# Per-slot scratch column for the Pool engine's gating instruction ahead of the row gathers in a GNN attention layer

A Trainium2 kernel in raw Bass, reviewed for correctness before it was run.

## The reference

~~~python
import numpy as np
import jax
import jax.numpy as jnp
def _softmax(x, axis=-1):
    return jax.nn.softmax(x, axis=axis)
def _gelu(x):
    return jax.nn.gelu(x, approximate=True)
def _silu(x):
    return jax.nn.silu(x)
def _sigmoid(x):
    return jax.nn.sigmoid(x)
def _layernorm(x, axis=-1, eps=1e-05):
    m = jnp.mean(x, axis=axis, keepdims=True)
    v = jnp.var(x, axis=axis, keepdims=True)
    return (x - m) / jnp.sqrt(v + eps)
def _scatter_add(tgt, idx, src, axis=0):
    return tgt.at[idx].add(src)
def _segment_sum(src, seg, n):
    return jax.ops.segment_sum(src, seg, n)
kernel_name = 'mk_gnn_resnorm_d1_gnn_r8_120e50'
def setup_inputs(seed: int=0):
    np.random.seed(seed)
    _w = jnp.asarray
    def _rec_inputs():
        import jax
        import jax.numpy as jnp
        _gk = jax.random.key(seed)
        x = -0.000202 + 1 * jax.random.normal(jax.random.fold_in(_gk, 1), (6250, 128), jnp.float32)
        src = jax.random.randint(jax.random.fold_in(_gk, 2), (100000,), 0, 6250, jnp.int32)
        dst = jnp.minimum((6250 * jax.random.uniform(jax.random.fold_in(_gk, 3), (100000,)) ** 2.0).astype(jnp.int32), 49999)
        _o = jnp.argsort(dst, stable=True)
        src = src[_o]
        dst = dst[_o]
        edge_attr_128 = -8.16379e-05 + 0.999858 * jax.random.normal(jax.random.fold_in(_gk, 12), (100000, 128), jnp.float32)
        return (x, src, dst, edge_attr_128)
    x, src, dst, edge_attr_128 = _rec_inputs()
    def _L0_gnn_setup():
        import jax, jax.numpy as jnp
        import numpy as np
        N, E, D = (6250, 100000, 128)
        SLOPE = 0.2
        key = jax.random.key(seed)
        ks = jax.random.split(key, 8)
        x = jax.random.normal(ks[0], (N, D), dtype=jnp.float32)
        alpha = jax.random.normal(ks[1], (E, D), dtype=jnp.float32)
        Wl = jax.random.normal(ks[2], (D, D), dtype=jnp.float32) / np.sqrt(D).astype(np.float32)
        bl = jax.random.normal(ks[3], (D,), dtype=jnp.float32) * 0.01
        Wr = jax.random.normal(ks[4], (D, D), dtype=jnp.float32) / np.sqrt(D).astype(np.float32)
        br = jax.random.normal(ks[5], (D,), dtype=jnp.float32) * 0.01
        src = jax.random.randint(ks[6], (E,), 0, N, dtype=jnp.int64)
        dst = jax.random.randint(ks[7], (E,), 0, N, dtype=jnp.int64)
        return {'x': x, 'alpha': alpha, 'Wl': Wl, 'bl': bl, 'Wr': Wr, 'br': br, 'src': src, 'dst': dst}
    _L0_gnn_all = _L0_gnn_setup()
    _L0_gnn_in = {k: v for k, v in _L0_gnn_all.items() if k in ('Wl', 'bl', 'Wr', 'br')}
    del _L0_gnn_all
    return {'x': x, 'src': src, 'dst': dst, 'edge_attr_128': edge_attr_128, 'L0_gnn_Wl': _L0_gnn_in['Wl'], 'L0_gnn_bl': _L0_gnn_in['bl'], 'L0_gnn_Wr': _L0_gnn_in['Wr'], 'L0_gnn_br': _L0_gnn_in['br']}
def reference(x, src, dst, edge_attr_128, L0_gnn_Wl, L0_gnn_bl, L0_gnn_Wr, L0_gnn_br):
    import jax
    import jax.numpy as jnp
    def _L0_gnn_ref(x, alpha, Wl, bl, Wr, br, src, dst):
        import jax, jax.numpy as jnp
        import numpy as np
        N, E, D = (6250, 100000, 128)
        SLOPE = 0.2
        n_nodes = x.shape[0]
        hl = x @ Wl.T + bl
        hr = x @ Wr.T + br
        s = (jnp.take(hl, src, axis=0) + jnp.take(hr, dst, axis=0)) * alpha
        s = jnp.where(s >= 0, s, SLOPE * s)
        smax = jax.ops.segment_max(s, dst, num_segments=n_nodes)
        e = jnp.exp(s - jnp.take(smax, dst, axis=0))
        denom = jax.ops.segment_sum(e, dst, num_segments=n_nodes)
        att = e / jnp.take(denom, dst, axis=0)
        msg = jnp.take(x, src, axis=0) * att
        return jax.ops.segment_sum(msg, dst, num_segments=n_nodes)
    x = _layernorm(x + _L0_gnn_ref(x, edge_attr_128, L0_gnn_Wl, L0_gnn_bl, L0_gnn_Wr, L0_gnn_br, src, dst), axis=-1)
    return x
_drawn_inputs = setup_inputs
def setup_inputs(seed=0):
    import zlib
    import numpy as np
    out = dict(_drawn_inputs(seed))
    spreads = {}
    factors = {'L0_gnn_bl': 8.0, 'L0_gnn_br': 8.0}
    for name, (base, spread) in spreads.items():
        noise = np.random.default_rng([zlib.crc32(name.encode()), seed]).standard_normal(out[name].shape)
        drawn = base * np.exp(spread * noise) if base else spread * noise
        out[name] = jnp.asarray(drawn.astype(out[name].dtype))
    for name, factor in factors.items():
        out[name] = (out[name] * factor).astype(out[name].dtype)
    return out
~~~

## The kernel before

This version failed with a data race:

~~~text
RaceCondition: Single-core race (core 0)
WRITE(gate) without proper synchronization with prior op WRITE(gate) which is Pool instruction #21, but this WRITE is only synchronized with Pool instructions through #11.
Prior Instruction I-590 :  PL TensorTensor wait:S[field_in0]>=16 out=[dt.int32@gate_set:[[1, 128], [1, 1]]] in=[dt.int32@field_set:[[48, 128], [1, 1]], dt.int32@field_set:[[48, 128], [1, 1]]] op=AluOpType.add 
Current Instruction I-604 :  PL TensorTensor wait:S[field_in1]>=16 out=[dt.int32@gate_set:[[1, 128], [1, 1]]] in=[dt.int32@field_set+12:[[48, 128], [1, 1]], dt.int32@field_set+12:[[48, 128], [1, 1]]] op=AluOpType.add 
~~~

~~~python
def build_gnn_layer(nc, x, src, dst, edge_attr, w_left, b_left, w_right, b_right, out):
    from contextlib import ExitStack
    import concourse.bass as bass
    from concourse import mybir
    f32, i32, bf16 = mybir.dt.float32, mybir.dt.int32, mybir.dt.bfloat16
    ALU = mybir.AluOpType
    ACT = mybir.ActivationFunctionType
    P = 128
    N, D = x.shape
    E = src.shape[0]
    TILES = 4
    GE = TILES * P
    GROUPS = -(-E // GE)
    BLOCKS = -(-N // P)
    STEPS = GROUPS + BLOCKS - 1
    LAST_BASE = E - GE
    OVERLAP = GROUPS * GE - E
    ROWS_LAST = N - (BLOCKS - 1) * P
    SLOTS = 4
    BIG = 1.0e38
    SLOPE = 0.2
    EPS = 1.0e-5
    HP = GROUPS // 2
    HE = 2 * GE
    CH = 7
    assert GROUPS % 2 == 0 and BLOCKS % CH == 0 and HP <= P and D == P and STEPS % SLOTS == 0
    rows_dram = nc.dram_tensor("gather_rows", [BLOCKS * P, 2 * D], f32, kind="Internal").ap()
    field_dram = nc.dram_tensor("edge_fields", [GROUPS * P, 3 * TILES], i32, kind="Internal").ap()
    mask_dram = nc.dram_tensor("start_mask", [HP, HE], bf16, kind="Internal").ap()
    ctx = ExitStack()
    with ctx:
        def sb(name, shape, dt=f32):
            return ctx.enter_context(nc.sbuf_tensor(name, shape, dt))
        def pb(name, shape=(P, 512)):
            return ctx.enter_context(nc.psum_tensor(name, list(shape), f32))
        def sem(name):
            return ctx.enter_context(nc.semaphore(name))
        right_all = sb("right_all", [P, BLOCKS, D])
        max_all = sb("max_all", [P, BLOCKS, D])
        acc_all = sb("acc_all", [P, BLOCKS, 2, D])
        xh_all = acc_all[:, :, :, :].rearrange("p b c d -> p b (c d)")
        prep = max_all[:, :, :].rearrange("p b d -> p (b d)")
        fields = prep[0:HP, 0:3 * HE].bitcast(i32).rearrange("p (r f) -> p r f", f=3 * TILES)
        dst_int = prep[0:HP, 3 * HE:4 * HE].bitcast(i32)
        dst_f = prep[0:HP, 4 * HE:5 * HE]
        differs = prep[0:HP, 5 * HE:6 * HE]
        field = sb("field", [P, SLOTS, 3 * TILES], i32)
        attr = sb("attr", [P, SLOTS, TILES * D])
        mask = sb("mask", [P, SLOTS, GE], bf16)
        xg = sb("xg", [P, SLOTS, TILES, 2 * D])
        src_int = xg[0:HP, 0, :, :].rearrange("p i d -> p (i d)")[:, 0:HE].bitcast(i32)
        hits = xg[0:HP, 1, :, :].rearrange("p i d -> p (i d)")[:, 0:2 * 256]\
            .rearrange("p (c k) -> p c k", c=2)
        mask_prep = xg[0:HP, 2, :, :].rearrange("p i d -> p (i d)")[:, 0:HE // 2].bitcast(bf16)
        rel = sb("rel", [P, 2, TILES])
        gate = sb("gate", [P, 1], i32)
        below = sb("below", [P, TILES])
        above = sb("above", [P, TILES])
        off = sb("off", [P, 2, TILES])
        onehot = sb("onehot", [P, SLOTS, TILES, P])
        ends = sb("ends", [P, 2, TILES, P])
        onehotT = sb("onehotT", [P, 2, TILES * P])
        v = sb("v", [P, TILES * D])
        s = sb("s", [P, 2, TILES, D])
        F = sb("F", [P, GE])
        FE = sb("FE", [P, 2, TILES, D + 4])
        absent = sb("absent", [P, 1])
        max_new = sb("max_new", [P, D])
        delta = sb("delta", [P, D])
        factor = sb("factor", [P, 2, D])
        z = sb("z", [P, TILES, D])
        ex = sb("ex", [P, 2, TILES, 2, D])
        ident = sb("ident", [P, P])
        ones = sb("ones", [P, P])
        iota_i = sb("iota_i", [P, 256], i32)
        iota_f = sb("iota_f", [P, 256])
        iota_n = iota_f[:, 0:P]
        bias_row = sb("bias_row", [1, 2 * D])
        w_in = sb("w_in", [P, 2, D])
        wT = sb("wT", [P, 2 * D])
        xT = sb("xT", [P, 2, P])
        prev_dst = sb("prev_dst", [HP, 2], i32)
        prev_blk = sb("prev_blk", [HP, 2], i32)
        group_id = sb("group_id", [HP, 2], i32)
        first_step = sb("first_step", [HP, 2])
        blk_f = sb("blk_f", [HP, 2])
        gid_f = sb("gid_f", [HP, 2])
        group_f = sb("group_f", [P, STEPS])
        block_f = sb("block_f", [P, STEPS])
        base_f = sb("base_f", [P, STEPS])
        node0 = sb("node0", [P, STEPS])
        group_t = sb("group_t", [1, STEPS], i32)
        block_t = sb("block_t", [1, STEPS], i32)
        base_t = sb("base_t", [1, STEPS], i32)
        stats = sb("stats", [P, CH, 6])
        mv = sb("mv", [P, CH, 2])
        std = sb("std", [P, CH])
        rstd = sb("rstd", [P, CH])
        eps = sb("eps", [P, 1])
        ps_ohT, ps_u, ps_sT, ps_FE, ps_G, ps_M, ps_sum = (
            pb(n) for n in ("ps_ohT", "ps_u", "ps_sT", "ps_FE", "ps_G", "ps_M", "ps_sum"))
        ps_x = [ps_ohT, ps_u]
        ps_left = [ps_sT, ps_FE]
        ps_right = [ps_G, ps_M]
        c_set = sem("c_set"); c_iota = sem("c_iota"); c_id = sem("c_id")
        w_in_s = sem("w_in_s"); b_in_s = sem("b_in_s"); x_in = [sem(f"x_in{i}") for i in range(CH)]
        t_in = sem("t_in"); t_set = sem("t_set"); p_in = sem("p_in")
        wT_ps = sem("wT_ps"); wT_sb = sem("wT_sb")
        xT_ps = sem("xT_ps"); xT_sb = sem("xT_sb"); h_ps = sem("h_ps"); h_sb = sem("h_sb")
        r_sb = sem("r_sb")
        rows_out = sem("rows_out"); tables_out = sem("tables_out")
        dv = sem("dv")
        hits_ok = sem("hits_ok"); sched_ps = sem("sched_ps"); sched_ok = sem("sched_ok")
        tables_ok = sem("tables_ok"); state_ok = sem("state_ok"); acc_zero = sem("acc_zero")
        field_in = [sem(f"field_in{i}") for i in range(SLOTS)]
        attr_in = [sem(f"attr_in{i}") for i in range(SLOTS)]
        mask_in = [sem(f"mask_in{i}") for i in range(SLOTS)]
        rows_in = [sem(f"rows_in{i}") for i in range(SLOTS)]
        rel_ok = sem("rel_ok"); oh_ok = sem("oh_ok"); off_ok = sem("off_ok"); side_ok = sem("side_ok")
        ohT_ps = sem("ohT_ps"); ohT_sb = sem("ohT_sb"); ends_ok = sem("ends_ok")
        u_ps = sem("u_ps"); v_ok = sem("v_ok"); s_ok = sem("s_ok"); sT_ps = sem("sT_ps")
        F_ok = sem("F_ok"); FE_ps = sem("FE_ps"); FE_sb = sem("FE_sb"); G_ps = sem("G_ps")
        absent_ok = sem("absent_ok"); max_ok = sem("max_ok"); delta_ok = sem("delta_ok")
        state_up = sem("state_up")
        factor_ok = sem("factor_ok"); M_ps = sem("M_ps"); z_ok = sem("z_ok"); e_ok = sem("e_ok")
        msg_ok = sem("msg_ok"); sum_ps = sem("sum_ps"); scaled = sem("scaled"); acc_ok = sem("acc_ok")
        xf_in = [sem("xf_in0"), sem("xf_in1")]
        fin = sem("fin"); y_ok = sem("y_ok"); var_ok = sem("var_ok"); std_ok = sem("std_ok")
        out_s = [sem("out_s0"), sem("out_s1")]
        xf = [xg[:, c, :, :].rearrange("p i d -> p (i d)")[:, 0:CH * D]
              .rearrange("p (b d) -> p b d", b=CH) for c in range(2)]
        def steps(eng, body, after):
            tail = STEPS - SLOTS
            for k in range(-1, SLOTS):
                body(k, k % SLOTS)
            with eng.Fori(SLOTS, tail, SLOTS) as k0:
                for j in range(SLOTS):
                    body(k0 + j, j)
            for k in range(tail, STEPS + after):
                body(k, k % SLOTS)
        def has(k):
            return not isinstance(k, int) or 0 <= k < STEPS
        block = ctx.enter_context(nc.Block())
        @block.sync
        def _(sp):
            sp.dma_start(w_in[:, 0, :], w_left).then_inc(w_in_s, 16)
            sp.dma_start(w_in[:, 1, :], w_right).then_inc(w_in_s, 16)
            sp.dma_start(bias_row[0:1, 0:D], b_left.rearrange("(a n) -> a n", a=1)).then_inc(b_in_s, 16)
            sp.dma_start(bias_row[0:1, D:2 * D], b_right.rearrange("(a n) -> a n", a=1)).then_inc(b_in_s, 16)
            for c in range(CH):
                b0, b1 = c * CH, min((c + 1) * CH, BLOCKS - 1)
                if c == CH - 1:
                    sp.wait_ge(c_set, 1)
                    sp.dma_start(xh_all[0:ROWS_LAST, BLOCKS - 1, 0:D], x[(BLOCKS - 1) * P:N, :])\
                        .then_inc(x_in[c], 16)
                sp.dma_start(xh_all[:, b0:b1, 0:D],
                             x[b0 * P:b1 * P, :].rearrange("(b p) d -> p b d", p=P)).then_inc(x_in[c], 16)
            for c in range(CH):
                sp.wait_ge(h_sb, CH * (c + 1))
                sp.dma_start(rows_dram[c * CH * P:(c + 1) * CH * P, :].rearrange("(b p) d -> p b d", p=P),
                             xh_all[:, c * CH:(c + 1) * CH, :]).then_inc(rows_out, 16)
            sp.wait_ge(tables_out, 32)
            sp.wait_ge(sched_ok, 1)
            def loads(k, j):
                if isinstance(k, int) and k < 0 or not has(k):
                    return
                if not isinstance(k, int) or k >= SLOTS:
                    sp.wait_ge(msg_ok, k - SLOTS + 1)
                g = sp.value_load(group_t[0:1, bass.ds(k, 1)], min_val=0, max_val=GROUPS - 1)
                r = sp.value_load(base_t[0:1, bass.ds(k, 1)], min_val=0, max_val=LAST_BASE)
                sp.dma_start(field[:, j, :], field_dram[bass.ds(g * P, P), :]).then_inc(field_in[j], 16)
                sp.dma_start(attr[:, j, :],
                             edge_attr[bass.ds(r, GE), :].rearrange("(p i) d -> p (i d)", i=TILES))\
                    .then_inc(attr_in[j], 16)
                m = mask_dram.rearrange("p (h e) -> (p h) e", h=2)[bass.ds(g, 1), :]
                sp.dma_start(mask[:, j, :], m.broadcast_to([P, GE])).then_inc(mask_in[j], 16)
            steps(sp, loads, 0)
            for c in range(CH):
                b0, b1 = c * CH, min((c + 1) * CH, BLOCKS - 1)
                if c < 2:
                    sp.wait_ge(msg_ok, STEPS)
                else:
                    sp.wait_ge(out_s[c % 2], 16 * (c // 2))
                if c == CH - 1:
                    sp.dma_start(xf[c % 2][0:ROWS_LAST, CH - 1, :], x[(BLOCKS - 1) * P:N, :])\
                        .then_inc(xf_in[c % 2], 16)
                sp.dma_start(xf[c % 2][:, 0:b1 - b0, :],
                             x[b0 * P:b1 * P, :].rearrange("(b p) d -> p b d", p=P)).then_inc(xf_in[c % 2], 16)
        @block.gpsimd
        def _(pool):
            nc.gpsimd.memset(xh_all[:, BLOCKS - 1, :], 0.0).then_inc(c_set, 1)
            nc.gpsimd.iota(iota_i[:, :], [[1, 256]], base=0, channel_multiplier=0).then_inc(c_iota, 1)
            nc.gpsimd.iota(group_id[:, :], [[HP, 2]], base=0, channel_multiplier=1).then_inc(c_iota, 1)
            nc.gpsimd.memset(ident[:, :], 0.0).then_inc(c_id, 1)
            pool.wait_ge(c_id, 1)
            nc.gpsimd.affine_select(out=ident[:, :], in_=ident[:, :], compare_op=ALU.not_equal, fill=1.0,
                                    base=0, pattern=[[-1, P]], channel_multiplier=1).then_inc(c_id, 1)
            nc.gpsimd.memset(ones[:, :], 1.0).then_inc(c_id, 1)
            pool.wait_ge(t_set, 3)
            whole = (HP - 1) * HE
            for t, a in ((dst_int, dst), (src_int, src)):
                pool.dma_start(t[0:HP - 1, :], a[0:whole].rearrange("(p e) -> p e", e=HE)).then_inc(t_in, 16)
                for lo, hi, at in ((whole, whole + GE, 0), (whole + GE, E, GE + OVERLAP)):
                    pool.dma_start(t[HP - 1:HP, at:at + hi - lo],
                                   a[lo:hi].rearrange("(a e) -> a e", a=1)).then_inc(t_in, 16)
            ends_of = dst[0:(GROUPS - 1) * GE].rearrange("(g e) -> g e", e=GE)[:, GE - 1:GE]
            pool.dma_start(prev_dst[1:HP, 0:1], ends_of[0:HP - 1, :], allow_slow_non_contiguous=True).then_inc(p_in, 16)
            pool.dma_start(prev_dst[:, 1:2], ends_of[HP - 1:GROUPS - 1, :], allow_slow_non_contiguous=True).then_inc(p_in, 16)
            pool.wait_ge(rows_out, 16 * CH)
            nc.gpsimd.memset(xh_all[:, :, :], 0.0).then_inc(acc_zero, 1)
            def gathers(k, j):
                if isinstance(k, int) and k < 0 or not has(k):
                    return
                n = k // SLOTS if isinstance(k, int) else (k - j) // SLOTS
                pool.wait_ge(field_in[j], 16 * n + 16)
                if not isinstance(k, int) or k >= SLOTS:
                    pool.wait_ge(msg_ok, k - SLOTS + 1)
                nc.gpsimd.tensor_tensor(gate[:, :], field[:, j, 0:1], field[:, j, 0:1], ALU.add)
                for i in range(TILES):
                    pool.indirect_dma_start(
                        out=xg[:, j, i, :], out_offset=None, in_=rows_dram,
                        in_offset=bass.IndirectOffsetOnAxis(ap=field[:, j, i:i + 1], axis=0),
                    ).then_inc(rows_in[j], 16)
            steps(pool, gathers, 0)
        @block.tensor
        def _(pe):
            pe.wait_ge(c_id, 3)
            pe.wait_ge(w_in_s, 32)
            for h in range(2):
                nc.tensor.transpose(ps_G[:, h * D:(h + 1) * D], w_in[:, h, :], ident[:, :]).then_inc(wT_ps, 1)
            pe.wait_ge(wT_sb, 1)
            pe.wait_ge(b_in_s, 32)
            def flip(b):
                if b % CH == 0:
                    pe.wait_ge(x_in[b // CH], 16 + 16 * (b // CH == CH - 1))
                if b >= 2:
                    pe.wait_ge(xT_sb, b - 1)
                nc.tensor.transpose(ps_x[b % 2][:, 0:P], xh_all[:, b, 0:D], ident[:, :]).then_inc(xT_ps, 1)
            flip(0)
            for b in range(BLOCKS):
                if b + 1 < BLOCKS:
                    flip(b + 1)
                pe.wait_ge(xT_sb, b + 1)
                if b >= 2:
                    pe.wait_ge(h_sb, b - 1)
                    pe.wait_ge(r_sb, b - 1)
                for h, bank in ((0, ps_left), (1, ps_right)):
                    half = slice(h * D, (h + 1) * D)
                    nc.tensor.matmul(bank[b % 2][:, 0:D], ones[0:1, :], bias_row[0:1, half], start=True, stop=False)
                    last = nc.tensor.matmul(bank[b % 2][:, 0:D], xT[:, b % 2, :], wT[:, half], start=False, stop=True)
                last.then_inc(h_ps, 1)
            pe.wait_ge(hits_ok, 2)
            for c in range(2):
                last = nc.tensor.matmul(ps_sum[:, 0:STEPS], ones[0:HP, :], hits[:, c, 0:STEPS],
                                        start=(c == 0), stop=(c == 1))
            last.then_inc(sched_ps, 1)
            pe.wait_ge(h_sb, BLOCKS)
            pe.wait_ge(r_sb, BLOCKS)
            pe.wait_ge(sched_ok, 1)
            sT_view = ps_sT[:, :].rearrange("d (p i) -> d i p", i=TILES)
            F_view = F[:, :].rearrange("d (p i) -> d i p", i=TILES)
            def body(k, j):
                if has(k) and not (isinstance(k, int) and k < 0):
                    pe.wait_ge(s_ok, k + 1)
                    for i in range(TILES):
                        last = nc.tensor.transpose(sT_view[:, i, :], s[:, j % 2, i, :], ident[:, :])
                    last.then_inc(sT_ps, 1)
                if has(k - 1):
                    jp = (j - 1) % SLOTS
                    pe.wait_ge(max_ok, k)
                    for i in range(TILES):
                        last = nc.tensor.matmul(ps_M[:, i * D:(i + 1) * D], onehotT[:, jp % 2, i * P:(i + 1) * P],
                                                max_new[:, :], start=True, stop=True)
                    last.then_inc(M_ps, 1)
                if has(k + 1):
                    jn = (j + 1) % SLOTS
                    pe.wait_ge(oh_ok, k + 2)
                    for i in range(TILES):
                        last = nc.tensor.transpose(ps_ohT[:, i * P:(i + 1) * P], onehot[:, jn, i, :], ident[:, :])
                    last.then_inc(ohT_ps, 1)
                if has(k):
                    pe.wait_ge(F_ok, k + 1)
                    for i in range(TILES):
                        last = nc.tensor.transpose(ps_FE[:, i * D:(i + 1) * D], F_view[:, i, :], ident[:, :])
                    last.then_inc(FE_ps, 1)
                if has(k + 1):
                    n = (k + 1) // SLOTS if isinstance(k, int) else (k + 1 - jn) // SLOTS
                    pe.wait_ge(rows_in[jn], 64 * n + 64)
                    nc.tensor.matmul(ps_u[:, :], ident[:, :], xg[:, jn, :, D:2 * D], start=True, stop=False)
                    b = pe.value_load(block_t[0:1, bass.ds(k + 1, 1)], min_val=0, max_val=BLOCKS - 1)
                    pe.wait_ge(ohT_sb, k + 2)
                    for i in range(TILES):
                        last = nc.tensor.matmul(ps_u[:, i * D:(i + 1) * D], onehotT[:, jn % 2, i * P:(i + 1) * P],
                                                right_all[:, bass.ds(b, 1), :].rearrange("p a d -> p (a d)"),
                                                start=False, stop=(i == TILES - 1))
                    last.then_inc(u_ps, 1)
                if has(k):
                    pe.wait_ge(FE_sb, k + 1)
                    pe.wait_ge(ends_ok, k + 1)
                    for i in range(TILES):
                        last = nc.tensor.matmul(ps_G[:, 0:D + 1], ends[:, j % 2, i, :], FE[:, j % 2, i, 0:D + 1],
                                                start=(i == 0), stop=(i == TILES - 1))
                    last.then_inc(G_ps, 1)
                if has(k - 1):
                    pe.wait_ge(msg_ok, k)
                    for i in range(TILES):
                        last = nc.tensor.matmul(ps_sum[:, 0:2 * D], onehot[:, jp, i, :],
                                                ex[:, jp % 2, i, :, :].rearrange("p c d -> p (c d)"),
                                                start=(i == 0), stop=(i == TILES - 1))
                    last.then_inc(sum_ps, 1)
            steps(pe, body, 1)
        @block.scalar
        def _(act):
            act.wait_ge(wT_ps, 2)
            nc.scalar.activation(wT[:, :], ps_G[:, 0:2 * D], ACT.Copy).then_inc(wT_sb, 1)
            for b in range(BLOCKS):
                act.wait_ge(h_ps, b + 1)
                nc.scalar.activation(xh_all[:, b, D:2 * D], ps_left[b % 2][:, 0:D], ACT.Copy).then_inc(h_sb, 1)
            act.wait_ge(tables_ok, 1)
            act.dma_start(field_dram.rearrange("(p r) f -> p r f", p=HP), fields).then_inc(tables_out, 16)
            act.dma_start(mask_dram, mask_prep).then_inc(tables_out, 16)
            def body(k, j):
                jp, jn = (j - 1) % SLOTS, (j + 1) % SLOTS
                if has(k - 1):
                    act.wait_ge(delta_ok, k)
                    if not isinstance(k, int) or k >= 3:
                        act.wait_ge(scaled, k - 2)
                    nc.scalar.activation(factor[:, jp % 2, :], delta[:, :], ACT.Exp).then_inc(factor_ok, 1)
                if has(k + 1):
                    act.wait_ge(ohT_ps, k + 2)
                    nc.scalar.activation(onehotT[:, jn % 2, :], ps_ohT[:, :], ACT.Copy).then_inc(ohT_sb, 1)
                if has(k - 1):
                    act.wait_ge(z_ok, k)
                    if not isinstance(k, int) or k >= 3:
                        act.wait_ge(sum_ps, k - 2)
                    nc.scalar.activation(ex[:, jp % 2, :, 0, :], z[:, :, :], ACT.Exp).then_inc(e_ok, 1)
                if has(k):
                    act.wait_ge(FE_ps, k + 1)
                    nc.scalar.activation(FE[:, j % 2, :, 0:D], ps_FE[:, :].rearrange("p (i d) -> p i d", i=TILES),
                                         ACT.Copy).then_inc(FE_sb, 1)
                if has(k + 1):
                    act.wait_ge(oh_ok, k + 2)
                    if not isinstance(k, int) or k >= 1:
                        act.wait_ge(G_ps, k)
                    for i in range(TILES):
                        last = nc.scalar.activation(ends[:, jn % 2, i, :], onehot[:, jn, i, :], ACT.Copy,
                                                    scale=field[:, jn, 2 * TILES + i:2 * TILES + i + 1].bitcast(f32))
                    last.then_inc(ends_ok, 1)
            act.wait_ge(sched_ok, 1)
            steps(act, body, 1)
            for c in range(CH):
                act.wait_ge(var_ok, c + 1)
                nc.scalar.activation(std[:, :], mv[:, :, 1], ACT.Sqrt, bias=eps[:, 0:1]).then_inc(std_ok, 1)
                act.wait_ge(y_ok, c + 1)
                b0, b1 = c * CH, min((c + 1) * CH, BLOCKS - 1)
                if c == CH - 1:
                    act.dma_start(out[(BLOCKS - 1) * P:N, :], xf[c % 2][0:ROWS_LAST, CH - 1, :])\
                        .then_inc(out_s[c % 2], 16)
                act.dma_start(out[b0 * P:b1 * P, :].rearrange("(b p) d -> p b d", p=P),
                              xf[c % 2][:, 0:b1 - b0, :]).then_inc(out_s[c % 2], 16)
            act.wait_ge(out_s[0], 16 * 5)
            act.wait_ge(out_s[1], 16 * 3)
        @block.vector
        def _(dve):
            n_dv = [0]
            def chained(ins):
                n_dv[0] += 1
                ins.then_inc(dv, 1)
                dve.wait_ge(dv, n_dv[0])
            V = nc.vector
            V.memset(dst_int, -1).then_inc(t_set, 1)
            V.memset(src_int, 0).then_inc(t_set, 1)
            V.memset(prev_dst[:, :], 0).then_inc(t_set, 1)
            V.memset(eps[:, :], EPS)
            V.memset(FE[:, :, :, D:D + 4], 1.0)
            for b in range(BLOCKS):
                dve.wait_ge(xT_ps, b + 1)
                if b >= 2:
                    dve.wait_ge(h_ps, b - 1)
                V.tensor_copy(xT[:, b % 2, :], ps_x[b % 2][:, 0:P]).then_inc(xT_sb, 1)
                if b >= 1:
                    dve.wait_ge(h_ps, b)
                    V.tensor_copy(right_all[:, b - 1, :], ps_right[(b - 1) % 2][:, 0:D]).then_inc(r_sb, 1)
            dve.wait_ge(h_ps, BLOCKS)
            V.tensor_copy(right_all[:, BLOCKS - 1, :], ps_right[(BLOCKS - 1) % 2][:, 0:D]).then_inc(r_sb, 1)
            dve.wait_ge(t_in, 96)
            fv = fields.rearrange("p r (f i) -> p r f i", f=3)
            quad = lambda a: a.rearrange("p (r i) -> p r i", i=TILES)
            V.tensor_copy(fv[:, :, 0, :], quad(src_int))
            chained(V.tensor_copy(dst_f, dst_int))
            V.tensor_copy(fv[:, :, 1, :].bitcast(f32), quad(dst_f))
            V.memset(mask_prep[:, 0:1], 0.0)
            chained(V.tensor_tensor(differs[:, 0:HE - 1], dst_f[:, 0:HE - 1], dst_f[:, 1:HE], ALU.not_equal))
            chained(V.tensor_scalar(mask_prep[:, 1:HE], differs[:, 0:HE - 1], -BIG, None, ALU.mult))
            V.memset(differs[:, GE - 1:GE], 1.0)
            chained(V.memset(differs[:, HE - 1:HE], 1.0))
            V.tensor_copy(fv[:, :, 2, :].bitcast(f32), quad(differs)).then_inc(tables_ok, 1)
            dve.wait_ge(p_in, 32)
            dve.wait_ge(c_iota, 2)
            chained(V.tensor_copy(iota_f[:, :], iota_i[:, :]))
            chained(V.tensor_scalar(prev_blk[:, :], prev_dst[:, :], 7, None, ALU.arith_shift_right))
            V.tensor_copy(gid_f[:, :], group_id[:, :])
            chained(V.tensor_copy(blk_f[:, :], prev_blk[:, :]))
            chained(V.tensor_tensor(first_step[:, :], gid_f[:, :], blk_f[:, :], ALU.add))
            for c in range(2):
                V.tensor_scalar(hits[:, c, 0:STEPS], iota_f[0:HP, 0:STEPS], first_step[:, c:c + 1], None,
                                ALU.is_ge).then_inc(hits_ok, 1)
            dve.wait_ge(sched_ps, 1)
            chained(V.tensor_scalar(group_f[:, :], ps_sum[:, 0:STEPS], -1.0, None, ALU.add))
            V.tensor_scalar(base_f[:, :], group_f[:, :], float(GE), float(LAST_BASE), ALU.mult, ALU.min)
            chained(V.tensor_tensor(block_f[:, :], iota_f[:, 0:STEPS], group_f[:, :], ALU.subtract))
            V.tensor_scalar(node0[:, :], block_f[:, :], float(P), None, ALU.mult)
            V.tensor_copy(group_t[:, :], group_f[0:1, :])
            V.tensor_copy(block_t[:, :], block_f[0:1, :])
            chained(V.tensor_copy(base_t[:, :], base_f[0:1, :]))
            V.memset(absent[:, :], 0.0).then_inc(sched_ok, 1)
            dve.wait_ge(tables_out, 32)
            V.memset(max_all[:, :, :], -BIG).then_inc(state_ok, 1)
            dve.wait_ge(state_ok, 1)
            dve.wait_ge(acc_zero, 1)
            def body(k, j):
                jp, jn = (j - 1) % SLOTS, (j + 1) % SLOTS
                now, prev, before, after = has(k), has(k - 1), has(k - 2), has(k + 1)
                if now:
                    n = k // SLOTS if isinstance(k, int) else (k - j) // SLOTS
                    dve.wait_ge(attr_in[j], 16 * n + 16)
                    dve.wait_ge(u_ps, k + 1)
                    V.tensor_tensor(v[:, :], ps_u[:, :], attr[:, j, :], ALU.mult).then_inc(v_ok, 1)
                    dve.wait_ge(v_ok, k + 1)
                    V.scalar_tensor_tensor(out=s[:, j % 2, :, :].rearrange("p i d -> p (i d)"), in0=v[:, :],
                                           scalar=SLOPE, in1=v[:, :], op0=ALU.mult, op1=ALU.max).then_inc(s_ok, 1)
                if before:
                    b = dve.value_load(block_t[0:1, bass.ds(k - 2, 1)], min_val=0, max_val=BLOCKS - 1)
                    acc = acc_all[:, bass.ds(b, 1), :, :].rearrange("p a c d -> p (a c) d")
                    dve.wait_ge(factor_ok, k - 1)
                    V.tensor_tensor(acc, acc, factor[:, j % 2, :].rearrange("p (a d) -> p a d", a=1)
                                    .broadcast_to([P, 2, D]), ALU.mult).then_inc(scaled, 1)
                    dve.wait_ge(scaled, k - 1)
                    dve.wait_ge(sum_ps, k - 1)
                    V.tensor_tensor(acc, acc, ps_sum[:, 0:2 * D].rearrange("p (c d) -> p c d", c=2), ALU.add)\
                        .then_inc(acc_ok, 1)
                if prev:
                    b = dve.value_load(block_t[0:1, bass.ds(k - 1, 1)], min_val=0, max_val=BLOCKS - 1)
                    old = max_all[:, bass.ds(b, 1), :].rearrange("p a d -> p (a d)")
                    dve.wait_ge(G_ps, k)
                    V.tensor_scalar(absent[:, :], ps_G[:, D:D + 1], -1.0, BIG, ALU.add, ALU.mult)\
                        .then_inc(absent_ok, 1)
                    dve.wait_ge(absent_ok, k)
                    if not isinstance(k, int) or k >= 2:
                        dve.wait_ge(state_up, k - 1)
                    V.scalar_tensor_tensor(out=max_new[:, :], in0=ps_G[:, 0:D], scalar=absent[:, 0:1], in1=old,
                                           op0=ALU.add, op1=ALU.max).then_inc(max_ok, 1)
                    dve.wait_ge(max_ok, k)
                    if not isinstance(k, int) or k >= 2:
                        dve.wait_ge(factor_ok, k - 1)
                    V.tensor_tensor(delta[:, :], old, max_new[:, :], ALU.subtract).then_inc(delta_ok, 1)
                    dve.wait_ge(delta_ok, k)
                    V.tensor_scalar(old, max_new[:, :], -BIG, None, ALU.max).then_inc(state_up, 1)
                if after:
                    n = (k + 1) // SLOTS if isinstance(k, int) else (k + 1 - jn) // SLOTS
                    dve.wait_ge(field_in[jn], 16 * n + 16)
                    V.tensor_scalar(rel[:, jn % 2, :], field[:, jn, TILES:2 * TILES].bitcast(f32),
                                    node0[:, bass.ds(k + 1, 1)], None, ALU.subtract).then_inc(rel_ok, 1)
                    dve.wait_ge(rel_ok, k + 2)
                    V.tensor_tensor(onehot[:, jn, :, :],
                                    iota_n.rearrange("p (a n) -> p a n", a=1).broadcast_to([P, TILES, P]),
                                    rel[:, jn % 2, :].rearrange("p (i a) -> p i a", a=1).broadcast_to([P, TILES, P]),
                                    ALU.is_equal).then_inc(oh_ok, 1)
                    V.tensor_scalar(below[:, :], rel[:, jn % 2, :], 0.0, -BIG, ALU.is_lt, ALU.mult)\
                        .then_inc(side_ok, 1)
                    V.tensor_scalar(above[:, :], rel[:, jn % 2, :], float(P - 1), -BIG, ALU.is_gt, ALU.mult)\
                        .then_inc(side_ok, 1)
                    dve.wait_ge(side_ok, 2 * k + 4)
                    V.tensor_tensor(off[:, jn % 2, :], below[:, :], above[:, :], ALU.add).then_inc(off_ok, 1)
                if now:
                    dve.wait_ge(mask_in[j], 16 * (k // SLOTS if isinstance(k, int) else (k - j) // SLOTS) + 16)
                    dve.wait_ge(sT_ps, k + 1)
                    V.tensor_tensor_scan(F[:, :], mask[:, j, :], ps_sT[:, :], -BIG, ALU.add, ALU.max)\
                        .then_inc(F_ok, 1)
                if prev:
                    dve.wait_ge(M_ps, k)
                    dve.wait_ge(off_ok, k)
                    for i in range(TILES):
                        last = V.scalar_tensor_tensor(out=z[:, i, :], in0=s[:, jp % 2, i, :],
                                                      scalar=off[:, jp % 2, i:i + 1], in1=ps_M[:, i * D:(i + 1) * D],
                                                      op0=ALU.add, op1=ALU.subtract)
                    last.then_inc(z_ok, 1)
                    dve.wait_ge(e_ok, k)
                    V.tensor_tensor(ex[:, jp % 2, :, 1, :], ex[:, jp % 2, :, 0, :], xg[:, jp, :, 0:D], ALU.mult)\
                        .then_inc(msg_ok, 1)
            steps(dve, body, 2)
            n_fin = [0]
            def done(ins):
                n_fin[0] += 1
                ins.then_inc(fin, 1)
                dve.wait_ge(fin, n_fin[0])
            dve.wait_ge(acc_ok, STEPS)
            for c in range(CH):
                y = xf[c % 2]
                den = acc_all[:, c * CH:(c + 1) * CH, 0, :]
                num = acc_all[:, c * CH:(c + 1) * CH, 1, :]
                done(V.tensor_scalar(den, den, 1.0e-30, None, ALU.max))
                done(V.reciprocal(den, den))
                done(V.tensor_tensor(num, num, den, ALU.mult))
                dve.wait_ge(xf_in[c % 2], 16 * (c // 2 + 1) + 16 * (c == CH - 1))
                done(V.tensor_tensor(y, y, num, ALU.add))
                for b in range(CH):
                    last = V.bn_stats(stats[:, b, :], y[:, b, :])
                done(last)
                for b in range(CH):
                    last = V.bn_aggr(mv[:, b, :], stats[:, b, :])
                last.then_inc(var_ok, 1)
                dve.wait_ge(std_ok, c + 1)
                done(V.reciprocal(rstd[:, :], std[:, :]))
                for b in range(CH):
                    last = V.tensor_scalar(y[:, b, :], y[:, b, :], mv[:, b, 0:1], rstd[:, b:b + 1],
                                           ALU.subtract, ALU.mult)
                last.then_inc(y_ok, 1)
_OUTS = [((6250, 128), "float32")]
def kernel(x, src, dst, edge_attr_128, L0_gnn_Wl, L0_gnn_bl, L0_gnn_Wr, L0_gnn_br):
    import numpy as np
    import concourse.bacc as bacc
    from concourse import mybir
    from concourse.bass_utils import run_bass_kernel_spmd
    nc = bacc.Bacc("TRN2", target_bir_lowering=False, num_devices=1)
    given = {"x_in": x, "src_in": src, "dst_in": dst, "edge_attr_in": edge_attr_128, "w_left": L0_gnn_Wl,
             "b_left": L0_gnn_bl, "w_right": L0_gnn_Wr, "b_right": L0_gnn_br}
    arrays = {n: np.ascontiguousarray(a) for n, a in given.items()}
    args = [nc.dram_tensor(n, a.shape, mybir.dt.from_np(a.dtype), kind="ExternalInput").ap()
            for n, a in arrays.items()]
    out = nc.dram_tensor("out", (6250, 128), mybir.dt.float32, kind="ExternalOutput").ap()
    build_gnn_layer(nc, *args, out)
    r = run_bass_kernel_spmd(nc, [arrays], core_ids=[0])
    return r.results[0]["out"]
~~~

## The change

The kernel streams sorted edges in groups of 512 through a four-slot pipeline. Pool gathers node rows by source index, while TensorE, ScalarE and VectorE run a segment softmax and accumulation. Before each step's four indirect gathers, a small Pool add reads the freshly loaded index field and writes a scratch tile named `gate`. The revision widens `gate` from one column to `SLOTS` columns, so each step writes the column of its own slot. A column is then reused only four steps later, behind the same `msg_ok` wait that protects the other slot buffers.

~~~diff
--- before.py
+++ after.py
@@ -52,9 +52,9 @@
         hits = xg[0:HP, 1, :, :].rearrange("p i d -> p (i d)")[:, 0:2 * 256]\
             .rearrange("p (c k) -> p c k", c=2)
         mask_prep = xg[0:HP, 2, :, :].rearrange("p i d -> p (i d)")[:, 0:HE // 2].bitcast(bf16)
         rel = sb("rel", [P, 2, TILES])
-        gate = sb("gate", [P, 1], i32)
+        gate = sb("gate", [P, SLOTS], i32)
         below = sb("below", [P, TILES])
         above = sb("above", [P, TILES])
         off = sb("off", [P, 2, TILES])
         onehot = sb("onehot", [P, SLOTS, TILES, P])
@@ -214,9 +214,9 @@
                 n = k // SLOTS if isinstance(k, int) else (k - j) // SLOTS
                 pool.wait_ge(field_in[j], 16 * n + 16)
                 if not isinstance(k, int) or k >= SLOTS:
                     pool.wait_ge(msg_ok, k - SLOTS + 1)
-                nc.gpsimd.tensor_tensor(gate[:, :], field[:, j, 0:1], field[:, j, 0:1], ALU.add)
+                nc.gpsimd.tensor_tensor(gate[:, j:j + 1], field[:, j, 0:1], field[:, j, 0:1], ALU.add)
                 for i in range(TILES):
                     pool.indirect_dma_start(
                         out=xg[:, j, i, :], out_offset=None, in_=rows_dram,
                         in_offset=bass.IndirectOffsetOnAxis(ap=field[:, j, i:i + 1], axis=0),
~~~

## The check

The check is the build for the chip, then a run in the instruction-level simulator with its race detector on. The run must end, and the outputs must be finite and agree with the reference within bounds. The ways it can end:

A. it passes
B. a data race: two accesses to the same memory (SBUF, PSUM or DRAM) that nothing orders, a PSUM bank conflict among them
C. a semaphore race: a wait that different increments can meet, or an increment or clear that is not ordered with a wait and can change what the wait sees
D. deadlock or hang: instructions wait on each other for ever, whether the build finds the cycle, the simulator stops, or the run times out
E. NaN or inf turns up in an output or on the way
F. wrong values: finite, but they differ from the reference by more than the check allows
G. a read of memory that was never written or still holds another tile's data, or an access out of bounds
H. the build refuses the kernel: no space, an operand or instruction that the hardware rules do not allow, or a check of the builder such as low-precision accumulation
I. the chip stops the program with an error

## The review, before the run

**`gate` (least trusted).** Only Pool writes it and nothing reads it. Steps 0 to 3 now write columns 0 to 3, so the reported overlap between steps 0 and 1 is gone. Step 4 writes column 0 again. The `tensor_tensor` still has no `then_inc`, so no semaphore ever reports that it finished.

Before its write, step 4 waits for `field_in[0] >= 32` and `msg_ok >= 1`. `msg_ok` comes from VectorE, whose only Pool-compute waits are `c_iota` and `acc_zero`, plus what PE passes on from `c_id`. The newest of these is `acc_zero`, set by the memset just before the first gate. The other link is `rows_in`, raised by gathers issued after the gate.

The open question is whether a Pool-issued DMA's completion proves that earlier Pool compute has finished. The old report gives evidence. Count back from gate #21 with waits fused: memset of `xh_all` is #20, the eight plain DMAs are #12 to #19, and `memset(ones)` is #11.

Step 1's gate was ordered "through #11". Yet SP's field load came after `sched_ok`, which VectorE raised after `t_in >= 96` and `p_in >= 32`, the completions of exactly #12 to #19. Had DMA completions carried Pool order, the report would say about #18 or #19. The value 11 is what `c_id >= 3` delivers through PE.

So `rows_in` does not prove gate #21 complete. Step 4 should be ordered only through #20, a write-after-write on `gate[:, 0:1]`. The GPSIMD Engine Reference of the Trainium skill agrees that consecutive Pool instructions do not order the cores among themselves.

**`field`.** The gate also reads `field[:, j, 0:1]`. SP overwrites slot 0 at step 4 after only `sp.wait_ge(msg_ok, k - SLOTS + 1)`, which has the same missing link to Pool's read at step 0. This write-after-read may be reported before the `gate` write, because Pool's step 4 waits for that load. A `then_inc` on the gate, with waits in Pool and SP, would close both.

**Slot buffers.** `xg`, `attr`, `mask` and `onehot` are reused after four steps.
- `msg_ok` for step k follows PE's `ps_u` matmul, the scan, and the `xg` product, so the loads are safe.
- `onehot` reuse is covered by `sum_ps >= k-1`.

**Two-deep buffers.**
- `ex` is held by `sum_ps`, `factor` by `scaled`, and `ends` by `G_ps`.
- `onehotT` is held because the `ohT_ps` increment follows the M matmuls in PE order.
- `below` and `above` are ordered by `v_ok` at the start and by the `G_ps` chain later.

**PSUM.** Every bank's rewrite waits on its reader: `ps_u` on `s_ok`, `ps_sT` on `F_ok`, `ps_FE` on `FE_sb`, `ps_G` and `ps_M` on `max_ok`, `ps_sum` on `msg_ok`, `ps_ohT` on `ohT_sb`. The `ps_u` group starts once over 512 columns and then accumulates.

**Counts.** GROUPS=196, BLOCKS=49, STEPS=244, a multiple of 4. `rows_in` gains 64 per use and is awaited at `64*n+64`. `out_s` ends at 80 and 48, matching the last waits. No wait cycle was found.

**Shapes and values.**
- `gate[:, j:j + 1]` is a legal [128, 1] int32 operand and costs 16 bytes per partition.
- The last group's 352 overlapped edges carry dst −1, so their one-hot rows are zero and their exponent is exp(−1e38) = 0.
- The scan reaches at most −2e38, which is finite in fp32.
- Group and block scheduling covers steps 0 to 243.

Numerics and initialisation look sound. The remaining risk is the unsignalled Pool instruction.

A 0.10, B 0.82, C 0.01, D 0.02, E 0.01, F 0.02, G 0.01, H 0.01, I 0.00

Forecast: B.

## The result

The version failed with a data race.

~~~text
RaceCondition: Single-core race (core 0)
READ(off) without proper synchronization with prior op WRITE(off) which is DVE instruction #152, but this READ is only synchronized with DVE instructions through #151.
Prior Instruction I-2617 : DVE TensorTensor wait:S[side_ok]>=6 out=[dt.float32@off_set:[[8, 128], [1, 4]]] in=[dt.float32@below_set:[[4, 128], [1, 4]], dt.float32@above_set:[[4, 128], [1, 4]]] op=AluOpType.add  update:S[off_ok]++1
Current Instruction I-2623 : DVE TensorScalarPtr wait:S[off_ok]>=1 out=[dt.float32@z_set:[[512, 128], [1, 128]]] in=[dt.float32@s_set:[[1024, 128], [1, 128]], dt.float32@off_set:[[8, 128], [1, 1]], dt.float32@ps_M_set:[[512, 128], [1, 128]]] op0=AluOpType.add reverse0=False op1=AluOpType.subtract reverse1=False apply_transpose=False is_tensor_scalar_addr=False is_scalar_tensor_tensor=True is_tensor_tensor_scan=False negate_second_output=False 
~~~

## The repair

A later version passed the same check. Against the failing version:

~~~diff
--- before.py
+++ after.py
@@ -56,7 +56,7 @@
         gate = sb("gate", [P, SLOTS], i32)
         below = sb("below", [P, TILES])
         above = sb("above", [P, TILES])
-        off = sb("off", [P, 2, TILES])
+        off = sb("off", [P, SLOTS, TILES])
         onehot = sb("onehot", [P, SLOTS, TILES, P])
         ends = sb("ends", [P, 2, TILES, P])
         onehotT = sb("onehotT", [P, 2, TILES * P])
@@ -116,6 +116,7 @@
         attr_in = [sem(f"attr_in{i}") for i in range(SLOTS)]
         mask_in = [sem(f"mask_in{i}") for i in range(SLOTS)]
         rows_in = [sem(f"rows_in{i}") for i in range(SLOTS)]
+        gate_ok = sem("gate_ok")
         rel_ok = sem("rel_ok"); oh_ok = sem("oh_ok"); off_ok = sem("off_ok"); side_ok = sem("side_ok")
         ohT_ps = sem("ohT_ps"); ohT_sb = sem("ohT_sb"); ends_ok = sem("ends_ok")
         u_ps = sem("u_ps"); v_ok = sem("v_ok"); s_ok = sem("s_ok"); sT_ps = sem("sT_ps")
@@ -165,6 +166,7 @@
                 if isinstance(k, int) and k < 0 or not has(k):
                     return
                 if not isinstance(k, int) or k >= SLOTS:
+                    sp.wait_ge(gate_ok, k - SLOTS + 1)
                     sp.wait_ge(msg_ok, k - SLOTS + 1)
                 g = sp.value_load(group_t[0:1, bass.ds(k, 1)], min_val=0, max_val=GROUPS - 1)
                 r = sp.value_load(base_t[0:1, bass.ds(k, 1)], min_val=0, max_val=LAST_BASE)
@@ -215,7 +217,8 @@
                 pool.wait_ge(field_in[j], 16 * n + 16)
                 if not isinstance(k, int) or k >= SLOTS:
                     pool.wait_ge(msg_ok, k - SLOTS + 1)
-                nc.gpsimd.tensor_tensor(gate[:, j:j + 1], field[:, j, 0:1], field[:, j, 0:1], ALU.add)
+                nc.gpsimd.tensor_tensor(gate[:, j:j + 1], field[:, j, 0:1], field[:, j, 0:1], ALU.add)\
+                    .then_inc(gate_ok, 1)
                 for i in range(TILES):
                     pool.indirect_dma_start(
                         out=xg[:, j, i, :], out_offset=None, in_=rows_dram,
@@ -471,7 +474,7 @@
                     V.tensor_scalar(above[:, :], rel[:, jn % 2, :], float(P - 1), -BIG, ALU.is_gt, ALU.mult)\
                         .then_inc(side_ok, 1)
                     dve.wait_ge(side_ok, 2 * k + 4)
-                    V.tensor_tensor(off[:, jn % 2, :], below[:, :], above[:, :], ALU.add).then_inc(off_ok, 1)
+                    V.tensor_tensor(off[:, jn, :], below[:, :], above[:, :], ALU.add).then_inc(off_ok, 1)
                 if now:
                     dve.wait_ge(mask_in[j], 16 * (k // SLOTS if isinstance(k, int) else (k - j) // SLOTS) + 16)
                     dve.wait_ge(sT_ps, k + 1)
@@ -482,7 +485,7 @@
                     dve.wait_ge(off_ok, k)
                     for i in range(TILES):
                         last = V.scalar_tensor_tensor(out=z[:, i, :], in0=s[:, jp % 2, i, :],
-                                                      scalar=off[:, jp % 2, i:i + 1], in1=ps_M[:, i * D:(i + 1) * D],
+                                                      scalar=off[:, jp, i:i + 1], in1=ps_M[:, i * D:(i + 1) * D],
                                                       op0=ALU.add, op1=ALU.subtract)
                     last.then_inc(z_ok, 1)
                     dve.wait_ge(e_ok, k)
~~~

## Which parts matter

Each of these was run through the same check:

- only the part of the repair at lines 474 to 474 (from `V.tensor_tensor(off[:, jn % 2, :], below[:, :], above[:, :], ALU.add).`) of the failing version: was refused by the build ("IndexError: index 2 for dimension 1 is out of range [0, 2) for [128, 2, 4]. Note bass does not support negative indexing. /   line 363, in build_gnn_layer: @block.vector /   line 491, in _: steps(dve, body, 2)")
- only the part of the repair at lines 485 to 485 (from `scalar=off[:, jp % 2, i:i + 1], in1=ps_M[:, i * D:(i + 1) * D],`) of the failing version: was refused by the build ("IndexError: index 2 for dimension 1 is out of range [0, 2) for [128, 2, 4]. Note bass does not support negative indexing. /   line 363, in build_gnn_layer: @block.vector /   line 491, in _: steps(dve, body, 2)")
- the repair without its part at lines 59 to 59 (from `off = sb("off", [P, 2, TILES])`) of the failing version: was refused by the build ("IndexError: index 2 for dimension 1 is out of range [0, 2) for [128, 2, 4]. Note bass does not support negative indexing. /   line 366, in build_gnn_layer: @block.vector /   line 494, in _: steps(dve, body, 2)")
- the repair without its part at lines 168 to 168 (from `sp.wait_ge(msg_ok, k - SLOTS + 1)`) of the failing version: failed with a data race ("RaceCondition: Single-core race (core 0) / WRITE(field) without proper synchronization with prior op READ(field) which is Pool instruction #21, but this WRITE is only synchronized with Pool instructions through #20. The current op is SDMA packets on HWDGE queue of SP (qSPDynamicHW) engines 0,1,2,3,4,5,6,7,8,9,10,11,12,13,14,15 (#31 on engine 0). / Prior Instruction I-590 :  PL TensorTensor wait:S[field_in0]>=16 out=[dt.int32@gate_set:[[4, 128], [1, 1]]] in=[dt.int32@field_set:[[48, 128], [1, 1]], dt.int32@field_set:[[48, 128], [1, 1]]] op=AluOpType.add  ")
- the repair without its part at lines 218 to 218 (from `nc.gpsimd.tensor_tensor(gate[:, j:j + 1], field[:, j, 0:1], field[:, j`) of the failing version: deadlocked ("DeadlockException: Deadlock detected! / simulate(): machine quiescent with 31 timeline(s) still parked — deadlock: /   core 0 I-1435: parked on DeviceAcquire { device: Engine { engine: PE, component: WAIT_STAGE }, role: OTHER, parts: DeviceParts { mask: 65535, mode: 0 } }")
- only the part of the repair at lines 59 to 59 (from `off = sb("off", [P, 2, TILES])`) of the failing version: failed with a data race, as before

## Why

**The fault.** `off` has two columns, but a DVE body with both stages writes step k+1 into it before it reads step k-1. The two steps have the same parity, so they share a column. The change did not touch these lines: the version before has the same fault, and its `gate` race was reported first.

- Body k, `after` stage: `V.tensor_tensor(off[:, jn % 2, :], below[:, :], above[:, :], ALU.add).then_inc(off_ok, 1)`, with jn belonging to step k+1.
- Body k, later `prev` stage: `scalar=off[:, jp % 2, i:i + 1]` after `dve.wait_ge(off_ok, k)`, with jp belonging to step k-1.

**Counting it out.** Body -1 writes step 0 into column 0, body 0 writes step 1 into column 1, and body 1 writes step 2 into column 0. The wait before each write is `2 * k + 4`, so the three values are 2, 4 and 6. The message's prior write waits on `side_ok` >= 6, so it is step 2's write in body 1.

The current instruction waits on `off_ok` >= 1, so it is body 1 computing `z` for step 0. That wait is met by step 0's write alone. The last DVE order it can rely on is `side_ok` >= 6, reached by the `above` instruction just before the `off` write. This fits "only synchronized with DVE instructions through #151" against #152.

A stronger wait, `off_ok` >= k+2 in the bodies that still write step k+1, should end this race report (not run); in the last bodies, which write no `off`, that count would never come. The reader would still get step k+1's offsets, because step k-1's are already gone.

**What the repair does for `off`.** Lines 59, 474 and 485 make four columns and index them by `jn` and `jp`. Body k now writes column (k+1)%4 and reads (k-1)%4. A column returns four steps later: it is read in body k-2 and rewritten in body k, after `dve.wait_ge(e_ok, k)` of the earlier body, which follows its `z`. This cures the fault, since the reader now gets its own step's offsets.

The runs show that line 59 and the index changes belong together; line 474 or line 485 alone with line 59 was not run. Line 59 alone fails with the race as before. Line 474 alone, line 485 alone, and the repair without line 59 are refused with an index error.

**The second race.** The failing version also held one behind the first. The Pool add on `gate` had no increment, so nothing told SP that its read of `field` had finished. The repair without its part at line 168 fails on exactly this: a write of `field` against Pool #21, ordered only through #20.

SP's step-4 load waits for `msg_ok` >= 1, which is raised after step 0's `z`. That is why the `off` race came first.

The increment at line 218 and the SP wait at line 168 go together. Step 4's `gate` write is then ordered too, because Pool first waits for the `field` load that SP issues after `gate_ok`. No Pool wait on `gate_ok` is needed, as the passing run shows.

Without line 218, SP stands in `loads` for step 4 at `sp.wait_ge(gate_ok, k - SLOTS + 1)`, ahead of its loads. The Pool add in `gathers` for step 0, which should raise `gate_ok`, raises nothing. SP therefore waits on a count that never comes. The printed line shows a PE instruction parked, which fits an engine downstream.

**What remains open.** No run shows the output values of the failing version, since the checker stopped it first. The three `off` lines without any `gate_ok` line were not run.

## On a chip

The `off` fault would do harm on a chip: by the code, step k-1 uses step k+1's offsets, and an in-block edge that meets a -1e38 there gets exp = 0 and drops out of both sums, with no error (not run). A scan stands between write and read, and the Trainium skill's "VectorE: DVE Perf Modes" reports that one intervening DVE op removes the stale read, so the new, wrong value is what should arrive. The missing order on `gate` and `field` should not change results, since nothing reads `gate` (from the code, not run).

## The review in hindsight

The letter was right, but the first failure was at another place. The step that went wrong is the list under "Two-deep buffers": it covers `ex`, `factor`, `ends`, `onehotT`, `below` and `above`, and leaves out `off`, which is declared `[P, 2, TILES]` in the same way. "Numerics and initialisation look sound" then passed over a value that is overwritten before use.

Writing body 1 out would have shown it: `after` writes `off[:, 2 % 2]`, then `prev` reads `off[:, 0 % 2]`, and the wait in between asks only for `off_ok` >= 1.

The `gate` and `field` argument was sound. The run without line 168 gives the predicted pair, Pool #21 against order through #20, and `field` is the buffer named, as the review allowed. Its proposed cure was larger than needed, since the increment with the SP wait, and no Pool wait, was enough.

The order of the two races could be read from the code. SP's step-4 load waits for `msg_ok` >= 1, which is raised only after step 0's `z` has read `off`.

## What to carry to other kernels

In a software pipeline, write down for each rotating buffer which step a body writes, which step it reads, and which comes first. A body that writes step k+1 before it reads step k-1 needs more than two columns, and every index must change along with the depth. A wait that an older increment already meets says nothing about a newer write to the same column. When a race report is fixed, check the same instruction's reads as well as its writes, since an instruction with no increment of its own can leave both unordered.
